# A change to a kernel

A Trainium2 kernel in raw Bass. Each change is traced through the code before it is run; then its result is given, and at the end why.

## The inputs

From the reference program:

~~~python
kernel_name = 'mk_gnn_resnorm_d4_gnn_r32_0fcd2e'
~~~

The reference program's inputs, by name, type and shape:

~~~text
x: float32 [3125, 128]
src: int32 [53125]
dst: int32 [53125]
edge_attr_64: float32 [53125, 64]
edge_weight: float32 [53125]
edge_weight1: float32 [53125, 1]
L0_gnn_W_lin: float32 [128, 128]
L0_gnn_b_lin: float32 [128]
L0_gnn_W_msg: float32 [128, 128]
L0_gnn_b_msg: float32 [128]
L0_gnn_W_upd: float32 [256, 128]
L0_gnn_b_upd: float32 [128]
L1_gnn_msg_W: float32 [2, 128, 257]
L1_gnn_msg_b: float32 [2, 128]
L1_gnn_gru_Wih: float32 [2, 384, 128]
L1_gnn_gru_Whh: float32 [2, 384, 128]
L1_gnn_gru_bih: float32 [2, 384]
L1_gnn_gru_bhh: float32 [2, 384]
L2_gnn_fw1: float32 [64, 128]
L2_gnn_fb1: float32 [128]
L2_gnn_fw2: float32 [128, 128]
L2_gnn_fb2: float32 [128]
L2_gnn_aw1: float32 [128, 128]
L2_gnn_ab1: float32 [128]
L2_gnn_aw2: float32 [128, 128]
L2_gnn_ab2: float32 [128]
L3_gnn_W1_l: float32 [128, 256]
L3_gnn_b1: float32 [256]
L3_gnn_W1_r: float32 [128, 256]
L3_gnn_W2_l: float32 [256, 128]
L3_gnn_b2: float32 [128]
L3_gnn_W2_r: float32 [256, 128]
~~~

## The kernel

This version passes the check below. Parts that the changes do not touch are left out, as marked.

~~~python
from contextlib import ExitStack
import concourse.bass as bass
from concourse import mybir
F32 = mybir.dt.float32
I32 = mybir.dt.int32
BF16 = mybir.dt.bfloat16
F16 = mybir.dt.float16
ALU = mybir.AluOpType
ACT = mybir.ActivationFunctionType
AX = mybir.AxisListType
P = 128
N_NODES = 3125
N_EDGES = 53125
D = 128
R = 64
NT = -(-N_NODES // P)
NP = NT * P
HALF = NP // 2
TE = 416
NB = NT + 1
G = 8
NS = -(-(TE + NB) // G) * G
REC = 132
NG = TE // G
SG = NS // G
U = 5
NO = NT // U
CT = 4
CW = CT * P
NC = -(-NT // CT)
KT = 4
TT = NS // KT
NPAIR = NC * NS
RING = 4
N_WEIGHTS = 26
EPS = 1e-5
PI = 3.141592653589793
CUTOFF = 5.0
EXP_AND_LN = "natural_log_exp_and_others"
assert RING & (RING - 1) == 0 and TT <= P and NS <= CW and CW <= 512 and HALF <= 2048
assert P * TE >= N_EDGES and NO * U == NT and NG % 2 == 0 and SG % 2 == 0
def build(nc, a, out):
    with ExitStack() as ctx:
        def sb(name, shape, dt=F32):
            return ctx.enter_context(nc.sbuf_tensor(name, shape, dt))
        def sem(name):
            return ctx.enter_context(nc.semaphore(name))
        def dram(name, shape, dt=F32):
            return nc.dram_tensor(name, shape, dt, kind="Internal").ap()
# ... lines 50 to 53 left out
        X = sb("X", [P, NT, REC])
        X2 = sb("X2", [P, NT, REC])
        RES = sb("RES", [P, NT, D])
        SIDE = sb("SIDE", [P, NB, D])
        BIG = sb("BIG", [P, U * NP])
# ... lines 59 to 63 left out
        def area(base, at, n, copies, dt=F32):
            v = base[:, at:at + n * copies]
            v = v.bitcast(dt) if dt != F32 else v
            return v.rearrange("p (c n) -> p c n", c=copies)
# ... lines 68 to 72 left out
        def edge_words(k, dt=F32):
            v = BIG[:, edge_at + k * TE:edge_at + (k + 1) * TE]
            return v.bitcast(dt) if dt != F32 else v
# ... lines 76 to 104 left out
        ident = sb("ident", [P, P])
        before = sb("before", [P, P])
        ones = sb("ones", [P, P])
        ones_t = sb("ones_t", [P, TE])
        iota_local = sb("iota_local", [P, CW], F16)
        tile_at_i = sb("tile_at_i", [P, KT], I32)
        tile_at = sb("tile_at", [P, KT])
# ... lines 112 to 133 left out
        H = G // 2
# ... lines 135 to 143 left out
        w_rest = area(BIG, 2 * G * P, TE, 2)
        row_in = area(BIG, 4 * G * P, H * P // 2, 2, BF16).rearrange("p c (k n) -> p c k n", k=H)
        bucket_in = area(BIG, 5 * G * P, H * NB // 2, 2, BF16).rearrange("p c (k b) -> p c k b", k=H)
        w_in = area(BIG, 6 * G * P, H * 3 * NB // 2, 2, BF16).rearrange("p c (k w b) -> p c k w b", k=H, w=3)
        fb2_rest = area(BIG, 7 * G * P, H * D, 2)[0:3]
        fb2_three = area(BIG, 8 * G * P, H * D // 2, 4, BF16)[0:3]
        smeta = sb("smeta", [P, NS, 4])
        col_f = sb("col_f", [P, NS])
        col_i = sb("col_i", [P, NS], I32)
        wsum3 = sb("wsum3", [P, NT])
        at = 2 * U * CW + RING * (CW + P) // 2
        row_c, col_c, iota_slot = [BIG[:, at + k * NS:at + (k + 1) * NS] for k in range(3)]
        at = at + 3 * NS
        row_t = area(BIG, at, KT * P // 2, 1, F16)[0:TT, 0, :]
        col_t = area(BIG, at + KT * P // 2, KT * P // 2, 1, F16)[0:TT, 0, :]
        col_next, col_valid, beyond = [BIG[0:TT, at + k * KT * P:at + (k + 1) * KT * P] for k in (1, 2, 3)]
        pair_hot = area(BIG, at + 4 * KT * P, KT * NS // 2, 2, F16)[0:TT].rearrange("p c (k n) -> p c k n", k=KT)
        many = sb("many", [TT, NC + 1, KT])
        member = sb("member", [TT, KT, NC + 1])
        start_hot = sb("start_hot", [TT, KT, NB])
        first = sb("first", [TT, KT])
        counted = sb("counted", [TT, KT])
        below_end = sb("below_end", [TT, KT, NT])
        members = sb("members", [TT, NC])
        chunk_ends = sb("chunk_ends", [TT, NC])
        chunk_starts = sb("chunk_starts", [TT, NC])
        chunk_starts_i = sb("chunk_starts_i", [TT, NC], I32)
        rank_a = sb("rank_a", [TT, KT, NC])
        pair_rank = sb("pair_rank", [TT, KT, NC])
        bounds_f = sb("bounds_f", [1, NC, NT])
        bounds = sb("bounds", [1, 1 + NC * NT], I32)
        pairs_up = sb("pairs_up", [1, 1], I32)
        ring_turns_i = sb("ring_turns_i", [1, 1], I32)
        pair_row = whole_side[:, 0:NPAIR + RING]
        pair_col = whole_x2[:, 0:NPAIR + RING]
        assert NPAIR + RING <= NB * D and NPAIR + RING <= NT * REC and at + 4 * KT * P + KT * NS <= U * NP
        stripe = area(BIG, 0, CW, U)
        turned = area(BIG, U * CW, CW, U)
        hot = area(BIG, 2 * U * CW, (CW + P) // 2, RING, BF16)
        deg_w = sb("deg_w", [P, NT, 2])
        rdeg = sb("rdeg", [P, NT])
# ... lines 185 to 198 left out
        PS = ctx.enter_context(nc.psum_tensor("PS", [P, 8, 512], F32))
        bank = [PS[:, k, :] for k in range(8)]
        flat = PS[:, :, :].rearrange("p k n -> p (k n)")
        made = {}
        def s(name):
            if name not in made:
                made[name] = sem(name)
            return made[name]
        def ge(eng, name, value):
            if not isinstance(value, int) or value > 0:
                eng.wait_ge(s(name), value)
        def rounds(eng, n, step):
            step(0)
            with eng.Fori(1, n) as o:
                step(o)
        def chunked(eng, step):
            step(0, 0)
            with eng.Fori(1, NO) as o:
                step(0, o)
            with eng.Fori(1, NC) as c:
                with eng.Fori(0, NO) as o:
                    step(c, o)
        def steps(eng, name, base=0):
            n = [base]
            def link(ins):
                n[0] = n[0] + 1
                ins.then_inc(s(name), 1)
                eng.wait_ge(s(name), n[0])
            return link
        def load(words, engine, low, high):
            return nc.values_load_multi_w_load_instructions(words, (engine,), min_val=low, max_val=high)[1]
        blk = ctx.enter_context(nc.Block())
        NORMED = ("L0", "L1b", "L2", "L3b")
        DENSE = ("L0", "L1a", "L1b", "L3a", "L3b")
        @blk.sync
        def _(sp):
# ... lines 235 to 243 left out
            def load_attr(o):
                for v in range(2):
                    g = 2 * o + v
                    ge(sp, "hidden_done", 2 * (g - 1))
                    sp.dma_start(attr[:, v, :], a["edge_attr"][:, bass.ds(g * (G * P), G * P)])\
                      .then_inc(s(f"attr_in{v}"), 16)
            sp.wait_ge(s("pos_ready"), 1)
            rounds(sp, NG // 2, load_attr)
            for v in range(2):
                sp.wait_ge(s(f"scattered{v}"), 16 * TE // 2)
            sp.dma_start(smeta[:, :, :], records.rearrange("(t p) f -> p t f", p=P)[:, :, D:REC])\
              .then_inc(s("smeta_in"), 16)
            def store(c, o):
                for u in range(U):
                    i = U * o + u
                    k = NT * c + i
                    sp.wait_ge(s("stripe_out"), k + 1)
                    sp.dma_start(by_dest[bass.ds(c * CT, CT), :, bass.ds(i * P, P)].rearrange("j p n -> p j n"),
                                 stripe[:, u, :].rearrange("p (j n) -> p j n", n=P)).then_inc(s(f"stripe_stored{u}"), 16)
                    sp.wait_ge(s("turned_out"), k + 1)
                    sp.dma_start(by_source[bass.ds(i, 1), :, bass.ds(c * CW, CW)].rearrange("o p n -> p (o n)"),
                                 turned[:, u, :]).then_inc(s(f"turned_stored{u}"), 16)
            chunked(sp, store)
            for u in range(U):
                sp.wait_ge(s(f"stripe_stored{u}"), 16 * NC * NO)
                sp.wait_ge(s(f"turned_stored{u}"), 16 * NC * NO)
            def stream(q):
                source = by_dest if DENSE[q].startswith("L3") else by_source
                def load_blocks(o):
                    for u in range(U):
                        i = U * o + u
                        ge(sp, "tile_sums", q * NT + i + 1 - U)
                        sp.dma_start(block[u], source[bass.ds(i, 1), :, 0:NP].rearrange("o p n -> p (o n)"))\
                          .then_inc(s(f"block_in{u}"), 16)
                rounds(sp, NO, load_blocks)
            for q in range(3):
# ... lines 280 to 282 left out
            def load_filters(o):
                for v in range(2):
                    g = 2 * o + v
                    ge(sp, "messages", g - 1)
                    sp.dma_start(filt[:, v, :, :],
                                 records.rearrange("(g k p) f -> g p k f", p=P, k=G)[bass.ds(g, 1)]
                                 .rearrange("o p k f -> p (o k) f")[:, :, 0:D])\
                      .then_inc(s(f"filter_in{v}"), 16)
# ... lines 291 to 294 left out
            sp.wait_ge(s("L3b_x"), NT)
            last = NT - 1
            sp.dma_start(out[0:last * P, :].rearrange("(j p) f -> p j f", p=P), X[:, 0:last, 0:D])\
              .then_inc(s("out_done"), 16)
# ... lines 299 to 302 left out
        def _(pool):
            pool.iota(iota_i, [[1, NP]], base=-HALF, channel_multiplier=0).then_inc(s("iota_set"), 1)
            pool.iota(tile_at_i[:, :], [[TT, KT]], base=0, channel_multiplier=1).then_inc(s("iota_set"), 1)
            pool.memset(ident[:, :], 0.0).then_inc(s("pool_filled"), 1)
            pool.memset(before[:, :], 1.0).then_inc(s("pool_filled"), 1)
            pool.wait_ge(s("pool_filled"), 2)
# ... lines 309 to 369 left out
            def log_part(c, w):
                act.wait_ge(s("mag_ready"), c + 1)
                act.activation(ex[:, w, :], mag[:, w, :], ACT.Exp).then_inc(s("ex_ready"), 1)
                act.wait_ge(s("ex_ready"), c + 1)
                act.activation(lg[:, w, :], ex[:, w, :], ACT.Ln, scale=0.5, bias=half[:, :]).then_inc(s("lg_ready"), 1)
            def filter_functions(o):
                for m in range(4):
                    c, w = 4 * o + m, m % 2
                    act.wait_ge(s("hidden_done"), c + 1)
                    ge(act, "soft_ready", c - 1)
                    act.activation(pre[:, w, :], bank[w], ACT.Identity, bias=fb1[:, :]).then_inc(s("pre_ready"), 1)
                    if m or not isinstance(o, int):
                        log_part(c - 1, 1 - w)
# ... lines 383 to 391 left out
            def out_turned(c, o, u):
                k = NT * c + U * o + u
                ge(act, f"turned_stored{u}", 16 * (NO * c + o))
                act.wait_ge(s("turned"), k + 1)
                act.activation(turned[:, u, :], bank[U + u % 3], ACT.Copy).then_inc(s("turned_out"), 1)
            def stripes(c, o):
                ends_at = load(bounds[0:1, bass.ds(NT * c + U * o + 1, U)], mybir.EngineType.Activation, 1, NPAIR)
                for u in range(U):
                    ge(act, f"stripe_stored{u}", 16 * (NO * c + o))
                    act.wait_ge(s("hot_used"), ends_at[u])
                    act.activation(stripe[:, u, :], bank[u], ACT.Copy).then_inc(s("stripe_out"), 1)
                    if u:
                        out_turned(c, o, u - 1)
                out_turned(c, o, U - 1)
            chunked(act, stripes)
            def each_tile(step):
                def five(o):
                    for u in range(U):
                        step(U * o + u)
                rounds(act, NO, five)
            def norm(layer):
                act.wait_ge(s("norm_var"), NORMED.index(layer) + 1)
                act.activation(std[:, :], var[:, 3, :], ACT.Sqrt, scale=0.25, bias=eps_t[:, :])\
                   .then_inc(s("norm_std"), 1)
            def l0(i):
                act.wait_ge(s("L0_turned"), i + 1)
                act.activation(t_s[:, 0:2 * D], bank[3][:, 0:2 * D], ACT.Copy).then_inc(s("L0_turned_out"), 1)
                act.activation(row_s[0:1, :], bank[3][0:1, 2 * D:3 * D], ACT.Copy).then_inc(s("L0_turned_out"), 1)
                act.wait_ge(s("L0_h"), i + 1)
                act.activation(h_s[:, 0:D], bank[4][:, 0:D], ACT.Identity, bias=b_lin[:, :]).then_inc(s("L0_h_out"), 1)
                act.activation(h_s[:, D:2 * D], bank[4][:, D:2 * D], ACT.Copy).then_inc(s("L0_h_out"), 1)
# ... lines 423 to 425 left out
                def step(i):
                    act.wait_ge(s(f"{layer}_turned"), i + 1)
                    act.activation(t_s[:, :], bank[3][:, 0:3 * D], ACT.Copy).then_inc(s(f"{layer}_turned_out"), 1)
                    act.activation(row_s[:, :], bank[3][0:2, 3 * D:4 * D], ACT.Copy)\
                       .then_inc(s(f"{layer}_turned_out"), 1)
                    act.wait_ge(s(f"{layer}_agg"), i + 1)
                    act.activation(h_s[:, 0:D], bank[4][:, 0:D], ACT.Copy).then_inc(s(f"{layer}_agg_out"), 1)
                    act.wait_ge(s(f"{layer}_gates_in"), i + 1)
                    ge(act, layer + ("_res" if layer == "L1b" else "_x"), i)
                    act.activation(gates[:, :], bank[5][:, 0:2 * D], ACT.Sigmoid).then_inc(s(f"{layer}_gates"), 1)
                    act.wait_ge(s(f"{layer}_new_in"), i + 1)
                    act.activation(g_t[:, 2, :], g_t[:, 1, :], ACT.Tanh).then_inc(s(f"{layer}_new"), 1)
# ... lines 438 to 442 left out
            def l2(o):
                act.wait_ge(s("L2_turned"), o + 1)
                act.activation(sum_t, flat[:, 4 * 512:4 * 512 + U * D], ACT.Copy).then_inc(s("L2_turned_out"), 1)
                act.wait_ge(s("L2_hidden"), o + 1)
                act.activation(apre, flat[:, 6 * 512:6 * 512 + U * D], ACT.Identity, bias=ab1[:, :])\
                   .then_inc(s("L2_pre"), 1)
                act.wait_ge(s("L2_mag"), o + 1)
                act.activation(aex, amag, ACT.Exp).then_inc(s("L2_ex"), 1)
                act.wait_ge(s("L2_ex"), o + 1)
                act.activation(alg, aex, ACT.Ln, scale=0.5, bias=half[:, :]).then_inc(s("L2_lg"), 1)
            rounds(act, NO, l2)
            norm("L2")
            def l3(i):
                act.wait_ge(s("L3a_turned"), i + 1)
                act.activation(t_s[:, 0:2 * D], bank[3][:, 0:2 * D], ACT.Copy).then_inc(s("L3a_turned_out"), 1)
                act.wait_ge(s("L3a_h"), i + 1)
                for c in range(2):
                    act.activation(h_s[:, c * D:(c + 1) * D], bank[4][:, c * D:(c + 1) * D], ACT.Relu,
                                   bias=b1[:, c:c + 1]).then_inc(s("L3a_h_out"), 1)
# ... lines 462 to 464 left out
        def _(dve):
# ... lines 466 to 480 left out
            def rank(b):
                link = steps(dve, "rank_steps", 5 * b)
                hot = onehot_all[:, bass.ds(b, 1), :].rearrange("p o t -> p (o t)")
                link(dve.tensor_scalar(hot, hi_f[:, :], iota_bucket[:, bass.ds(b, 1)], None, ALU.is_equal))
                link(dve.tensor_tensor_scan(scan, ones_t[:, :], hot, 0.0, ALU.mult, ALU.add))
                link(dve.tensor_tensor(picked, scan, hot, ALU.mult))
                link(dve.tensor_tensor(pos[:, :], pos[:, :], picked, ALU.add))
                link(dve.tensor_copy(counts[:, bass.ds(b, 1)], scan[:, TE - 1:TE]))
# ... lines 489 to 538 left out
            def scale_filter(c, m):
                w, v = m % 2, m // 2
                if w == 0:
                    ge(dve, f"scattered{v}", (16 * G) * ((c - m) // 4) if isinstance(c, int) else (c - m) * (4 * G))
                    dve.sem_inc(s("dve_turns"), 1)
                    dve.tensor_copy(rec[:, v, :, D:REC], meta[:, bass.ds(c * H, G), :]).then_inc(s("rec_data"), 1)
                dve.wait_ge(s("filter_done"), c + 1)
                dve.tensor_tensor(rec[:, v, w * H:(w + 1) * H, 0:D],
                                  bank[2 + w].rearrange("p (k f) -> p k f", k=H),
                                  cut[:, bass.ds(c * H, H)].unsqueeze(2).to_broadcast([P, H, D]),
                                  ALU.mult).then_inc(s("rec_filter"), 1)
            def softplus(c, w):
                dve.wait_ge(s("lg_ready"), c + 1)
                ge(dve, "filter_done", c - 1)
                dve.scalar_tensor_tensor(soft[:, w, :], pre[:, w, :], 0.0, lg[:, w, :], ALU.max, ALU.add)\
                   .then_inc(s("soft_ready"), 1)
            def filter_vectors(o):
                for m in range(4):
# ... lines 557 to 562 left out
                    dve.tensor_tensor(row_in[:, w, :, :], iota_one16[:, :].unsqueeze(1).to_broadcast([P, H, P]),
                                      meta[:, bass.ds(c * H, H), 0:1].to_broadcast([P, H, P]), ALU.is_equal)\
                       .then_inc(s("weights_placed"), 1)
                    dve.tensor_tensor(bucket_in[:, w, :, :], iota_bucket[:, 0:NB].unsqueeze(1).to_broadcast([P, H, NB]),
                                      hi_f[:, bass.ds(c * H, H)].unsqueeze(2).to_broadcast([P, H, NB]), ALU.is_equal)\
# ... lines 568 to 570 left out
                    dve.wait_ge(s("buckets_in"), c + 1)
                    dve.tensor_tensor(w_in[:, w, :, :, :], bucket_in[:, w, :, :].unsqueeze(2).to_broadcast([P, H, 3, NB]),
                                      w_part[:, bass.ds(c * H, H), 0:3].unsqueeze(3).to_broadcast([P, H, 3, NB]),
                                      ALU.mult).then_inc(s("weights_placed"), 1)
                    if m > 1 or not isinstance(o, int):
                        scale_filter(c - 2, (m - 2) % 4)
            rounds(dve, NG // 2, filter_vectors)
            softplus(2 * NG - 1, 1)
            scale_filter(2 * NG - 2, 2)
            scale_filter(2 * NG - 1, 3)
            dve.wait_ge(s("weights_summed"), 2 * NG)
            link(dve.tensor_copy(deg_w[:, :, 0], bank[4][:, 0:NT]))
            link(dve.tensor_tensor(wsum3[:, :], deg_w[:, :, 0], bank[4][:, NB:NB + NT], ALU.add))
            link(dve.tensor_tensor(deg_w[:, :, 0], wsum3[:, :], bank[4][:, 2 * NB:2 * NB + NT], ALU.add))
            link(dve.tensor_copy(iota_slot, iota_i[:, HALF:HALF + NS]))
            link(dve.memset(bucket_of[:, :], 0.0))
            for b in range(NB - 1):
                link(dve.scalar_tensor_tensor(bucket_of[:, :], iota_slot, ends[:, b:b + 1], bucket_of[:, :],
                                              ALU.is_ge, ALU.add))
            link(dve.tensor_copy(bucket_i[:, :], bucket_of[:, :]))
            for t in range(2):
                link(dve.tensor_tensor(gate_bias[:, t, 0:2 * D], b_ih[:, t, 0:2 * D], b_hh[:, t, 0:2 * D], ALU.add))
                link(dve.tensor_copy(gate_bias[:, t, 2 * D:3 * D], b_ih[:, t, 2 * D:3 * D]))
                link(dve.tensor_copy(gate_bias[:, t, 3 * D:4 * D], b_hh[:, t, 2 * D:3 * D]))
            for k in range(KT):
                link(dve.tensor_scalar(start_hot[:, k, :], starts[0:TT, :], tile_at[0:TT, k:k + 1], None, ALU.is_equal))
                link(dve.tensor_scalar(below_end[:, k, :], ends[0:TT, 0:NT], tile_at[0:TT, k:k + 1], None, ALU.is_gt))
            link(dve.tensor_reduce(first[:, :], start_hot[:, :, :], AX.X, ALU.max))
            link(dve.tensor_scalar(counted[:, :], tile_at[0:TT, :], starts[0:TT, NT:NT + 1], None, ALU.is_lt))
            link(dve.memset(many[:, :, :], 0.0))
            dve.wait_ge(s("smeta_in"), 16)
            link(dve.tensor_copy(row_c, smeta[:, :, 0]))
            dve.tensor_copy(col_c, smeta[:, :, 1]).then_inc(s("slots_split"), 1)
            dve.tensor_copy(col_i[:, :], smeta[:, :, 1]).then_inc(s("slot_tables"), 1)
            dve.wait_ge(s("slots_turned"), 1)
            link(dve.tensor_copy(row_t, bank[0][0:TT, :]))
            link(dve.tensor_scalar(col_t, bank[1][0:TT, :], -float(HALF), None, ALU.add))
            link(dve.tensor_scalar(col_next, bank[1][0:TT, :], 1.0, None, ALU.add))
            link(dve.scalar_tensor_tensor(col_valid, row_t, 0.0, col_next, ALU.is_gt, ALU.mult))
            for c in range(NC):
                link(dve.tensor_scalar(beyond, col_valid, float(c * CW), None, ALU.is_gt))
                link(dve.tensor_reduce(many[:, c, :], beyond.rearrange("p (k n) -> p k n", k=KT), AX.X, ALU.add))
            link(dve.tensor_tensor(member[:, :, 0:NC].rearrange("p k c -> p c k"), many[:, 0:NC, :],
                                   many[:, 1:NC + 1, :], ALU.is_gt))
            link(dve.tensor_tensor(member[:, :, 0:NC], member[:, :, 0:NC],
                                   first[:, :].unsqueeze(2).to_broadcast([TT, KT, NC]), ALU.max))
            link(dve.tensor_tensor(member[:, :, 0:NC], member[:, :, 0:NC],
                                   counted[:, :].unsqueeze(2).to_broadcast([TT, KT, NC]), ALU.mult))
            dve.memset(bounds[:, 0:1], 0).then_inc(s("members_ready"), 1)
            dve.wait_ge(s("pairs_ranked"), 1)
            link(dve.tensor_copy(members[:, :], bank[2][0:TT, 32:32 + NC]))
            link(dve.tensor_tensor_scan(chunk_ends[:, :], ones_t[0:TT, 0:NC], members[:, :], 0.0, ALU.mult, ALU.add))
            link(dve.tensor_tensor(chunk_starts[:, :], chunk_ends[:, :], members[:, :], ALU.subtract))
            link(dve.tensor_copy(chunk_starts_i[:, :], chunk_starts[:, :]))
            link(dve.tensor_tensor(bounds_f[:, :, :], bank[3][0:1, 0:NC * NT].rearrange("p (c i) -> p c i", c=NC),
                                   chunk_starts[0:1, :].unsqueeze(2).to_broadcast([1, NC, NT]), ALU.add))
            link(dve.tensor_copy(bounds[:, 1:1 + NC * NT], bounds_f[:, :, :].rearrange("p c i -> p (c i)")))
            link(dve.tensor_scalar(pairs_up[:, :], chunk_ends[0:1, NC - 1:NC], float(RING - 1), None, ALU.add))
            link(dve.tensor_scalar(ring_turns_i[:, :], pairs_up[:, :], RING.bit_length() - 1, None, ALU.arith_shift_right))
            link(dve.memset(pair_row[:, NPAIR:], 0.0))
            link(dve.memset(pair_col[:, NPAIR:], 0.0))
            link(dve.scalar_tensor_tensor(rank_a[:, :, :], bank[2][0:TT, 0:32].rearrange("p (k c) -> p k c", k=KT)[:, :, 0:NC],
                                          1.0, member[:, :, 0:NC], ALU.add, ALU.mult))
            dve.tensor_scalar(pair_rank[:, :, :], rank_a[:, :, :], -1.0, None, ALU.add).then_inc(s("bounds_ready"), 1)
            dve.wait_ge(s("bounds_ready"), 1)
            begins = load(chunk_starts_i[0:1, :], mybir.EngineType.DVE, 0, NPAIR - NS)
            def pair_cols(c):
                dve.wait_ge(s("pairs_listed"), c + 1)
                ge(dve, "pair_cols_out", c)
                dve.tensor_scalar(pair_col[:, bass.ds(begins[c], NS)], bank[5 + 2 * (c % 2)][:, 0:NS],
                                  float(HALF - c * CW), None, ALU.add).then_inc(s("pair_cols_out"), 1)
            for c in range(NC):
                ge(dve, "pairs_listed", c - 1)
                for k in range(KT):
                    dve.tensor_scalar(pair_hot[:, c % 2, k, :], iota_local[0:TT, 0:NS], pair_rank[:, k, c:c + 1], None,
                                      ALU.is_equal).then_inc(s("pairs_hot"), 1)
                if c:
                    pair_cols(c - 1)
            pair_cols(NC - 1)
            dve.wait_ge(s("pair_cols_out"), NC)
            dve.wait_ge(s("pair_rows_out"), NC)
            def one_hots(o):
                for r in range(RING):
                    q = RING * o + r
                    ge(dve, "hot_used", q - (RING - 1))
                    dve.tensor_scalar(hot[:, r, 0:CW], iota_local[:, :], pair_col[:, bass.ds(q, 1)], None, ALU.is_equal)\
                       .then_inc(s("hot_ready"), 1)
                    dve.tensor_scalar(hot[:, r, CW:CW + P], iota_one16[:, :], pair_row[:, bass.ds(q, 1)], None,
                                      ALU.is_equal).then_inc(s("hot_ready"), 1)
            one_hots(0)
            ring_turns = load(ring_turns_i[0:1, :], mybir.EngineType.DVE, NC * NT // RING, NPAIR // RING + 1)[0]
            with dve.Fori(1, ring_turns) as o:
                one_hots(o)
            dve.wait_ge(s("stripe_out"), NC * NT)
            def tile_of(T, i):
                return T[:, bass.ds(i, 1), 0:D].rearrange("p o f -> p (o f)")
            def statistics(i):
                return dve.bn_stats(stats[:, bass.ds(i, 1), :].rearrange("p o f -> p (o f)"), tile_of(RES, i))
            def norm(layer):
                n = NORMED.index(layer)
                link = steps(dve, "norm_steps", 6 * n)
                link(dve.tensor_tensor(var[:, 0, :], stats[:, :, 1], stats[:, :, 4], ALU.subtract))
                link(dve.tensor_tensor(var[:, 1, :], var[:, 0, :], var[:, 0, :], ALU.mult))
# ... lines 674 to 679 left out
                link(dve.reciprocal(rstd[:, :], std[:, :]))
                with dve.Fori(0, NO) as o:
                    for u in range(U):
                        i = U * o + u
# ... lines 684 to 687 left out
                def five(o):
                    for u in range(U):
                        i = U * o + u
                        dve.wait_ge(s("tile_sums"), DENSE.index(layer) * NT + i + 1)
                        if finish:
                            ge(dve, f"{layer}_res", i)
                        step(i, bank[u % 3])
                        if finish and (u or not isinstance(o, int)):
                            statistics(i - 1).then_inc(s(f"{layer}_stats"), 1)
# ... lines 697 to 703 left out
            def l0(i, sums):
                link = steps(dve, "L0_steps", 5 * i)
                link(dve.tensor_copy(x_s[:, :], tile_of(X, i)))
                link(dve.tensor_copy(deg_w[:, bass.ds(i, 1), 1], sums[:, D:D + 1]))
                link(dve.tensor_scalar(dcol[:, 0:1], sums[:, D:D + 1], 1.0, None, ALU.max))
                link(dve.reciprocal(dcol[:, 1:2], dcol[:, 0:1]))
                link(dve.tensor_tensor(dcol[:, 2:3], sums[:, D:D + 1], dcol[:, 1:2], ALU.mult))
                dve.tensor_scalar(y_s[:, :], sums[:, 0:D], dcol[:, 1:2], None, ALU.mult).then_inc(s("L0_taken"), 1)
                dve.wait_ge(s("L0_update"), i + 1)
                dve.scalar_tensor_tensor(tile_of(RES, i), bank[5][:, 0:D], 0.0, tile_of(X, i), ALU.max, ALU.add)\
                   .then_inc(s("L0_res"), 1)
# ... lines 715 to 744 left out
            def add_sums(g, v):
                dve.wait_ge(s("group_summed"), g + 1)
                buckets = load(bucket_i[0:1, bass.ds(g * G, G)], mybir.EngineType.DVE, 0, NB - 1)
                for k, b in enumerate(buckets):
                    t = g * G + k
                    part = bank[2 * v + k // H][:, (k % H) * D:(k % H + 1) * D]
                    dve.tensor_tensor(tile_of(SIDE, b), tile_of(SIDE, b), part, ALU.add).then_inc(s("sums_added"), 1)
                    dve.wait_ge(s("sums_added"), t + 1)
# ... lines 753 to 767 left out
            def l2(o):
                ge(dve, "L2_turned", o)
                dve.tensor_copy(sum_s.rearrange("p (j f) -> p j f", j=U), SIDE[:, bass.ds(o * U, U), :])\
                   .then_inc(s("L2_sums"), 1)
                dve.wait_ge(s("L2_pre"), o + 1)
                dve.scalar_tensor_tensor(amag, apre, -1.0, apre, ALU.mult, ALU.min).then_inc(s("L2_mag"), 1)
                dve.wait_ge(s("L2_lg"), o + 1)
                dve.scalar_tensor_tensor(asp, apre, 0.0, alg, ALU.max, ALU.add).then_inc(s("L2_soft"), 1)
                dve.wait_ge(s("L2_update"), o + 1)
                dve.tensor_tensor(RES[:, bass.ds(o * U, U), :], flat[:, 4 * 512:4 * 512 + U * D]
                                  .rearrange("p (j f) -> p j f", j=U), X[:, bass.ds(o * U, U), 0:D], ALU.add)\
                   .then_inc(s("L2_res"), 1)
# ... lines 780 to 785 left out
            def l3a(i, sums):
                link = steps(dve, "L3a_steps", 3 * i)
                link(dve.tensor_copy(x_s[:, :], tile_of(X, i)))
                link(dve.tensor_scalar(dcol[:, 0:1], sums[:, D:D + 1], 1.0, None, ALU.max))
                link(dve.reciprocal(rdeg[:, bass.ds(i, 1)], dcol[:, 0:1]))
                dve.tensor_scalar(y_s[:, :], sums[:, 0:D], rdeg[:, bass.ds(i, 1)], None, ALU.mult)\
                   .then_inc(s("L3a_taken"), 1)
                dve.wait_ge(s("L3a_update"), i + 1)
                dve.tensor_copy(tile_of(X2, i), bank[5][:, 0:D]).then_inc(s("L3a_x"), 1)
                dve.tensor_copy(tile_of(SIDE, i), bank[5][:, D:2 * D]).then_inc(s("L3a_x"), 1)
            each_tile("L3a", l3a, finish=False)
            dve.wait_ge(s("L3a_x"), 2 * NT)
            def l3b(i, sums):
                dve.scalar_tensor_tensor(y_s[:, :], sums[:, 0:D], rdeg[:, bass.ds(i, 1)], tile_of(SIDE, i),
                                         ALU.mult, ALU.add).then_inc(s("L3b_taken"), 1)
                dve.wait_ge(s("L3b_taken"), i + 1)
                dve.tensor_tensor(tile_of(RES, i), y_s[:, :], tile_of(X, i), ALU.add).then_inc(s("L3b_res"), 1)
            each_tile("L3b", l3b)
        @blk.tensor
        def _(pe):
# ... lines 806 to 815 left out
            def second(c, m):
                w = m % 2
                pe.wait_ge(s("soft_ready"), c + 1)
                ge(pe, "rec_filter", c - 1)
                pe.matmul(bank[2 + w], ones16[:, :], fb2_parts[:, :], start=True, stop=False)
                for k in range(H):
                    last = pe.matmul(bank[2 + w][:, k * D:(k + 1) * D], soft[:, w, k * P:(k + 1) * P], fw2[:, :],
                                     start=False, stop=(k == H - 1))
                last.then_inc(s("filter_done"), 1)
            def filters(o):
                for m in range(4):
                    c, w, v = 4 * o + m, m % 2, m // 2
                    if w == 0:
                        pe.wait_ge(s(f"attr_in{v}"), 16 * (o + 1))
                    ge(pe, "pre_ready", c - 1)
                    pe.matmul(bank[w], fw1[:, :], attr[:, v, w * H * P:(w + 1) * H * P], start=True, stop=True)\
                      .then_inc(s("hidden_done"), 1)
                    if m > 1 or not isinstance(o, int):
                        second(c - 2, m)
                    pe.wait_ge(s("weights_placed"), 2 * c + 2)
                    for k in range(H):
                        last = pe.matmul(bank[4][:, 0:3 * NB], row_in[:, w, k, :],
                                         w_in[:, w, k, :, :].rearrange("p w b -> p (w b)"),
                                         start=(isinstance(c, int) and c == 0 and k == 0), stop=True,
                                         skip_group_check=True)
                    last.then_inc(s("weights_summed"), 1)
            rounds(pe, NG // 2, filters)
            second(2 * NG - 2, 2)
            second(2 * NG - 1, 3)
            pe.wait_ge(s("rec_filter"), 2 * NG)
            pe.wait_ge(s("slots_split"), 1)
            for k in range(KT):
                pe.transpose(bank[0][0:TT, k * P:(k + 1) * P], row_c[:, k * TT:(k + 1) * TT], ident[:, :])
                last = pe.transpose(bank[1][0:TT, k * P:(k + 1) * P], col_c[:, k * TT:(k + 1) * TT], ident[:, :])
            last.then_inc(s("slots_turned"), 1)
            pe.wait_ge(s("members_ready"), 1)
            for k in range(KT):
                for before_k in range(k):
                    pe.matmul(bank[2][0:TT, 8 * k:8 * k + NC], ones[0:TT, 0:TT], member[:, before_k, 0:NC],
                              start=(before_k == 0), stop=False)
                pe.matmul(bank[2][0:TT, 8 * k:8 * k + NC], before[0:TT, 0:TT], member[:, k, 0:NC],
                          start=(k == 0), stop=True)
            for k in range(KT):
                pe.matmul(bank[2][0:TT, 32:32 + NC], ones[0:TT, 0:TT], member[:, k, 0:NC],
                          start=(k == 0), stop=(k == KT - 1))
            for c in range(NC):
                for k in range(KT):
                    last = pe.matmul(bank[3][0:1, c * NT:(c + 1) * NT], member[:, k, c:c + 1], below_end[:, k, :],
                                     start=(k == 0), stop=(k == KT - 1))
            last.then_inc(s("pairs_ranked"), 1)
            for c in range(NC):
                pe.wait_ge(s("pairs_hot"), KT * (c + 1))
                ge(pe, "pair_rows_out", c - 1)
                ge(pe, "pair_cols_out", c - 1)
                for of, to in ((row_t, bank[4 + 2 * (c % 2)]), (col_t, bank[5 + 2 * (c % 2)])):
                    for k in range(KT):
                        last = pe.matmul(to[:, 0:NS], of[:, k * P:(k + 1) * P], pair_hot[:, c % 2, k, :],
                                         start=(k == 0), stop=(k == KT - 1))
                last.then_inc(s("pairs_listed"), 1)
            pe.wait_ge(s("pair_rows_out"), NC)
            pe.wait_ge(s("pair_cols_out"), NC)
            def count(q, u, starting):
                r = q % RING
                pe.wait_ge(s("hot_ready"), 2 * q + 2)
                pe.matmul(bank[u], hot[:, bass.ds(r, 1), CW:CW + P].rearrange("p o n -> p (o n)"),
                          hot[:, bass.ds(r, 1), 0:CW].rearrange("p o n -> p (o n)"),
                          start=starting, stop=True, skip_group_check=True).then_inc(s("hot_used"), 1)
            def turn(c, o, u):
                k = NT * c + U * o + u
                pe.wait_ge(s("stripe_out"), k + 1)
                ge(pe, "turned_out", k - 1)
                for j in range(CT):
                    last = pe.transpose(bank[U + u % 3][:, j * P:(j + 1) * P], stripe[:, u, j * P:(j + 1) * P],
                                        ident[:, :])
                last.then_inc(s("turned"), 1)
            def buckets(c, o):
                cuts = load(bounds[0:1, bass.ds(NT * c + U * o, U + 1)], mybir.EngineType.PE, 0, NPAIR)
                for u in range(U):
                    ge(pe, "stripe_out", NT * c + U * (o - 1) + u + 1)
                    count(cuts[u], u, True)
                    with pe.Fori(cuts[u] + 1, cuts[u + 1]) as q:
                        count(q, u, False)
                    if u:
                        turn(c, o, u - 1)
                turn(c, o, U - 1)
            chunked(pe, buckets)
            pe.wait_ge(s("turned_out"), NC * NT)
            def dense(q, x, width, stages):
                layer = DENSE[q]
                cuts = [NT * k // (len(stages) + 1) for k in range(len(stages) + 2)]
                def five(o):
                    for u in range(U):
# ... lines 908 to 910 left out
                        for k in range(len(stages) + 1):
                            for j in range(cuts[k], cuts[k + 1]):
                                last = pe.matmul(bank[u % 3][:, 0:width], block[u][:, j * P:(j + 1) * P],
                                                 x[:, j, 0:width], start=(j == 0), stop=(j == NT - 1),
                                                 skip_group_check=True)
                            if k < len(stages) and (u or not isinstance(o, int)):
                                stages[k](i - 1)
                        last.then_inc(s("tile_sums"), 1)
                rounds(pe, NO, five)
                for stage in stages:
                    stage(NT - 1)
            def tile_of(T, i):
                return T[:, bass.ds(i, 1), 0:D].rearrange("p o f -> p (o f)")
            def l0_turn(i):
                pe.wait_ge(s("L0_taken"), i + 1)
                pe.transpose(bank[3][:, 0:D], y_s[:, :], ident[:, :])
                pe.transpose(bank[3][:, D:2 * D], x_s[:, :], ident[:, :])
                pe.transpose(bank[3][0:1, 2 * D:3 * D], dcol[:, 2:3], ident[:, :]).then_inc(s("L0_turned"), 1)
            def l0_hidden(i):
                pe.wait_ge(s("L0_turned_out"), 2 * i + 2)
                pe.matmul(bank[4][:, 0:D], W_lin[:, :], t_s[:, D:2 * D], start=True, stop=True)
                pe.matmul(bank[4][:, D:2 * D], W_msg[:, :], t_s[:, 0:D], start=True, stop=False)
                pe.matmul(bank[4][:, D:2 * D], b_msg[:, :], row_s[0:1, :], start=False, stop=True)\
                  .then_inc(s("L0_h"), 1)
            def l0_update(i):
                pe.wait_ge(s("L0_h_out"), 2 * i + 2)
                ge(pe, "L0_res", i)
                pe.matmul(bank[5][:, 0:D], h_s[:, 0:D], W_upd[:, 0, :], start=True, stop=False)
                pe.matmul(bank[5][:, 0:D], h_s[:, D:2 * D], W_upd[:, 1, :], start=False, stop=False)
                pe.matmul(bank[5][:, 0:D], ones[0:1, :], b_upd[:, :], start=False, stop=True)\
                  .then_inc(s("L0_update"), 1)
            pe.wait_ge(s("x_in"), 16)
            dense(0, X, D + 1, [l0_turn, l0_hidden, l0_update])
            def l1(layer, t, x):
                def turn(i):
                    pe.wait_ge(s(f"{layer}_taken"), i + 1)
                    pe.transpose(bank[3][:, 0:D], y_s[:, :], ident[:, :])
                    pe.transpose(bank[3][:, D:2 * D], dx[:, :], ident[:, :])
                    pe.transpose(bank[3][:, 2 * D:3 * D], x_s[:, :], ident[:, :])
                    pe.transpose(bank[3][0:2, 3 * D:4 * D], dcol[:, 0:2], ident[:, :]).then_inc(s(f"{layer}_turned"), 1)
                def aggregate(i):
                    pe.wait_ge(s(f"{layer}_turned_out"), 2 * i + 2)
                    pe.matmul(bank[4][:, 0:D], W_a[:, t, :], t_s[:, 0:D], start=True, stop=False)
                    pe.matmul(bank[4][:, 0:D], W_b[:, t, :], t_s[:, D:2 * D], start=False, stop=False)
                    pe.matmul(bank[4][:, 0:D], wc_b[:, t, :], row_s[:, :], start=False, stop=True)\
                      .then_inc(s(f"{layer}_agg"), 1)
                def gate(i):
                    pe.wait_ge(s(f"{layer}_agg_out"), i + 1)
                    ge(pe, f"{layer}_new_in", i)
                    b5, xt = bank[5], t_s[:, 2 * D:3 * D]
                    pe.matmul(b5[:, 0:3 * D], h_s[:, 0:D], W_ih[:, t, :], start=True, stop=False,
                              skip_group_check=True)
                    pe.matmul(b5[:, 0:2 * D], xt, W_hh[:, t, 0:2 * D], start=False, stop=False, skip_group_check=True)
                    pe.matmul(b5[:, 3 * D:4 * D], xt, W_hh[:, t, 2 * D:3 * D], start=False, stop=False,
                              skip_group_check=True)
                    pe.matmul(b5[:, :], ones[0:1, :], gate_bias[:, t, :], start=False, stop=True,
                              skip_group_check=True).then_inc(s(f"{layer}_gates_in"), 1)
                return [turn, aggregate, gate]
            pe.wait_ge(s("L0_x"), NT)
# ... lines 970 to 972 left out
            def sum_groups(o):
                for v in range(2):
                    g = 2 * o + v
                    pe.wait_ge(s("rows_hot"), g + 1)
                    pe.wait_ge(s("messages"), g + 1)
                    ge(pe, "sums_added", G * (g - 1))
                    for k in range(G):
                        last = pe.matmul(bank[2 * v + k // H][:, (k % H) * D:(k % H + 1) * D], row_f[:, v, k, :],
                                         msg[:, v, k, :], start=True, stop=True)
                    last.then_inc(s("group_summed"), 1)
            rounds(pe, SG // 2, sum_groups)
            pe.wait_ge(s("sums_added"), NS)
            def l2(o):
                pe.wait_ge(s("L2_sums"), o + 1)
                ge(pe, "L2_res", o)
                for u in range(U):
                    last = pe.transpose(flat[:, 4 * 512 + u * D:4 * 512 + (u + 1) * D], sum_s[:, u * D:(u + 1) * D],
                                        ident[:, :])
                last.then_inc(s("L2_turned"), 1)
                pe.wait_ge(s("L2_turned_out"), o + 1)
                pe.matmul(bank[6], aw1[:, :], sum_t[:, 0:512], start=True, stop=True)
# ... lines 994 to 996 left out
                for u in range(U):
                    to = flat[:, 4 * 512 + u * D:4 * 512 + (u + 1) * D]
                    pe.matmul(to, asp[:, u * D:(u + 1) * D], aw2[:, :], start=True, stop=False)
                    last = pe.matmul(to, ones[0:1, :], ab2[:, :], start=False, stop=True)
                last.then_inc(s("L2_update"), 1)
            rounds(pe, NO, l2)
            def l3_turn(i):
                pe.wait_ge(s("L3a_taken"), i + 1)
                pe.transpose(bank[3][:, 0:D], y_s[:, :], ident[:, :])
                pe.transpose(bank[3][:, D:2 * D], x_s[:, :], ident[:, :]).then_inc(s("L3a_turned"), 1)
            def l3_hidden(i):
                pe.wait_ge(s("L3a_turned_out"), i + 1)
                for c in range(2):
                    pe.matmul(bank[4][:, c * D:(c + 1) * D], W1_l[:, c * D:(c + 1) * D], t_s[:, 0:D],
                              start=True, stop=False)
                    last = pe.matmul(bank[4][:, c * D:(c + 1) * D], W1_r[:, c * D:(c + 1) * D], t_s[:, D:2 * D],
                                     start=False, stop=True)
                last.then_inc(s("L3a_h"), 1)
            def l3_update(i):
                pe.wait_ge(s("L3a_h_out"), 2 * i + 2)
                ge(pe, "L3a_x", 2 * i)
                pe.matmul(bank[5][:, 0:2 * D], h_s[:, 0:D], W2[:, 0, :], start=True, stop=False)
                pe.matmul(bank[5][:, 0:2 * D], h_s[:, D:2 * D], W2[:, 1, :], start=False, stop=False)
                pe.matmul(bank[5][:, 0:2 * D], ones[0:1, :], b2[:, :], start=False, stop=True)\
                  .then_inc(s("L3a_update"), 1)
# ... lines 1022 to 1025 left out
def kernel(x, src, dst, edge_attr_64, edge_weight, edge_weight1, L0_gnn_W_lin, L0_gnn_b_lin, L0_gnn_W_msg,
# ... lines 1027 to 1032 left out
    def padded(v, rows, fill=0):
        v = np.asarray(v)
        out = np.full((rows, *v.shape[1:]), fill, v.dtype)
        out[:v.shape[0]] = v
        return out
# ... lines 1038 to 1042 left out
    laid = {
# ... lines 1044 to 1053 left out
        "fb2": np.tile(np.asarray(L2_gnn_fb2), (3, G // 2)),
# ... lines 1055 to 1061 left out
    for name, v in laid.items():
        v = np.ascontiguousarray(v)
        arrays["in_" + name] = v
        given[name] = nc.dram_tensor("in_" + name, v.shape, mybir.dt.from_np(v.dtype), kind="ExternalInput").ap()
    out = nc.dram_tensor("out", (N_NODES, D), F32, kind="ExternalOutput").ap()
# ... lines 1067 to 1070 left out
~~~

## The check

Each version is built for the chip and then run in the instruction-level simulator with its race detector on. The run must end, and the outputs must be finite and agree with the reference within bounds. A version can fail by a data race, a semaphore race, a deadlock, NaN or inf, wrong values, a read of memory that it has not written, or a refusal by the build. The simulator fills memory that was never written with NaN and refuses most reads of bytes that still belong to an earlier tile. The race detector takes semaphore waits and drains, with what follows from them, as order. Queue order serves between TensorE's matmuls and transposes, except in the row-tile case below; on another engine it does not order a compute instruction's write after an earlier compute instruction's read, whatever the distance. It also counts as data races, when nothing orders them, two engines on one PSUM bank and 32-partition quadrant, reads included; two matmuls from different row tiles of one tiling mode into one bank and quadrant; and two Pool instructions in which different Q7 cores both read or both write the same 16 partitions, the cores being counted from each operand's start partition. A wait on an engine's compute instruction covers its earlier compute instructions. Most reads of SBUF or PSUM bytes last written under another tensor's name are refused, padding included.

## Change 1, to the kernel above

~~~diff
--- before.py
+++ after.py
@@ -160,8 +160,11 @@
         pair_hot = area(BIG, at + 4 * KT * P, KT * NS // 2, 2, F16)[0:TT].rearrange("p c (k n) -> p c k n", k=KT)
         many = sb("many", [TT, NC + 1, KT])
         member = sb("member", [TT, KT, NC + 1])
-        start_hot = sb("start_hot", [TT, KT, NB])
-        first = sb("first", [TT, KT])
+        not_below_start = sb("not_below_start", [TT, KT, NT])
+        in_bucket = sb("in_bucket", [TT, KT, NT])
+        starts_t = sb("starts_t", [NB, 1])
+        first_hot = sb("first_hot", [NT, NS])
+        lacking = sb("lacking", [NT, NC])
         counted = sb("counted", [TT, KT])
         below_end = sb("below_end", [TT, KT, NT])
         members = sb("members", [TT, NC])
@@ -593,9 +596,9 @@
                 link(dve.tensor_copy(gate_bias[:, t, 2 * D:3 * D], b_ih[:, t, 2 * D:3 * D]))
                 link(dve.tensor_copy(gate_bias[:, t, 3 * D:4 * D], b_hh[:, t, 2 * D:3 * D]))
             for k in range(KT):
-                link(dve.tensor_scalar(start_hot[:, k, :], starts[0:TT, :], tile_at[0:TT, k:k + 1], None, ALU.is_equal))
+                link(dve.tensor_scalar(not_below_start[:, k, :], starts[0:TT, 0:NT], tile_at[0:TT, k:k + 1], None, ALU.is_le))
                 link(dve.tensor_scalar(below_end[:, k, :], ends[0:TT, 0:NT], tile_at[0:TT, k:k + 1], None, ALU.is_gt))
-            link(dve.tensor_reduce(first[:, :], start_hot[:, :, :], AX.X, ALU.max))
+            link(dve.tensor_tensor(in_bucket[:, :, :], below_end[:, :, :], not_below_start[:, :, :], ALU.mult))
             link(dve.tensor_scalar(counted[:, :], tile_at[0:TT, :], starts[0:TT, NT:NT + 1], None, ALU.is_lt))
             link(dve.memset(many[:, :, :], 0.0))
             dve.wait_ge(s("smeta_in"), 16)
@@ -613,10 +616,17 @@
             link(dve.tensor_tensor(member[:, :, 0:NC].rearrange("p k c -> p c k"), many[:, 0:NC, :],
                                    many[:, 1:NC + 1, :], ALU.is_gt))
             link(dve.tensor_tensor(member[:, :, 0:NC], member[:, :, 0:NC],
-                                   first[:, :].unsqueeze(2).to_broadcast([TT, KT, NC]), ALU.max))
-            link(dve.tensor_tensor(member[:, :, 0:NC], member[:, :, 0:NC],
                                    counted[:, :].unsqueeze(2).to_broadcast([TT, KT, NC]), ALU.mult))
-            dve.memset(bounds[:, 0:1], 0).then_inc(s("members_ready"), 1)
+            link(dve.memset(bounds[:, 0:1], 0))
+            link(dve.tensor_copy(starts_t[:, :], bank[2][0:NB, P:P + 1]))
+            dve.tensor_scalar(first_hot[:, :], iota_slot[0:NT, :], starts_t[0:NT, :], None, ALU.is_equal)\
+               .then_inc(s("members_ready"), 1)
+            dve.wait_ge(s("bucket_chunks"), 1)
+            dve.tensor_scalar(lacking[:, :], bank[3][0:NT, 0:NC], 0.0, None, ALU.is_equal).then_inc(s("lacking_ready"), 1)
+            dve.wait_ge(s("stand_ins"), 1)
+            dve.tensor_tensor(member[:, :, 0:NC], member[:, :, 0:NC],
+                              bank[2][0:TT, 0:32].rearrange("p (k c) -> p k c", k=KT)[:, :, 0:NC], ALU.max)\
+               .then_inc(s("members_ready"), 1)
             dve.wait_ge(s("pairs_ranked"), 1)
             link(dve.tensor_copy(members[:, :], bank[2][0:TT, 32:32 + NC]))
             link(dve.tensor_tensor_scan(chunk_ends[:, :], ones_t[0:TT, 0:NC], members[:, :], 0.0, ALU.mult, ALU.add))
@@ -653,8 +663,7 @@
                 for r in range(RING):
                     q = RING * o + r
                     ge(dve, "hot_used", q - (RING - 1))
-                    dve.tensor_scalar(hot[:, r, 0:CW], iota_local[:, :], pair_col[:, bass.ds(q, 1)], None, ALU.is_equal)\
-                       .then_inc(s("hot_ready"), 1)
+                    dve.tensor_scalar(hot[:, r, 0:CW], iota_local[:, :], pair_col[:, bass.ds(q, 1)], None, ALU.is_equal)
                     dve.tensor_scalar(hot[:, r, CW:CW + P], iota_one16[:, :], pair_row[:, bass.ds(q, 1)], None,
                                       ALU.is_equal).then_inc(s("hot_ready"), 1)
             one_hots(0)
@@ -822,6 +831,14 @@
                     last = pe.matmul(bank[2 + w][:, k * D:(k + 1) * D], soft[:, w, k * P:(k + 1) * P], fw2[:, :],
                                      start=False, stop=(k == H - 1))
                 last.then_inc(s("filter_done"), 1)
+            def sum_weights(c, w):
+                pe.wait_ge(s("weights_placed"), 2 * c + 2)
+                for k in range(H):
+                    last = pe.matmul(bank[4][:, 0:3 * NB], row_in[:, w, k, :],
+                                     w_in[:, w, k, :, :].rearrange("p w b -> p (w b)"),
+                                     start=(isinstance(c, int) and c == 0 and k == 0), stop=True,
+                                     skip_group_check=True)
+                last.then_inc(s("weights_summed"), 1)
             def filters(o):
                 for m in range(4):
                     c, w, v = 4 * o + m, m % 2, m // 2
@@ -830,25 +847,30 @@
                     ge(pe, "pre_ready", c - 1)
                     pe.matmul(bank[w], fw1[:, :], attr[:, v, w * H * P:(w + 1) * H * P], start=True, stop=True)\
                       .then_inc(s("hidden_done"), 1)
+                    if m or not isinstance(o, int):
+                        sum_weights(c - 1, 1 - w)
                     if m > 1 or not isinstance(o, int):
                         second(c - 2, m)
-                    pe.wait_ge(s("weights_placed"), 2 * c + 2)
-                    for k in range(H):
-                        last = pe.matmul(bank[4][:, 0:3 * NB], row_in[:, w, k, :],
-                                         w_in[:, w, k, :, :].rearrange("p w b -> p (w b)"),
-                                         start=(isinstance(c, int) and c == 0 and k == 0), stop=True,
-                                         skip_group_check=True)
-                    last.then_inc(s("weights_summed"), 1)
             rounds(pe, NG // 2, filters)
+            sum_weights(2 * NG - 1, 1)
             second(2 * NG - 2, 2)
             second(2 * NG - 1, 3)
             pe.wait_ge(s("rec_filter"), 2 * NG)
             pe.wait_ge(s("slots_split"), 1)
             for k in range(KT):
                 pe.transpose(bank[0][0:TT, k * P:(k + 1) * P], row_c[:, k * TT:(k + 1) * TT], ident[:, :])
-                last = pe.transpose(bank[1][0:TT, k * P:(k + 1) * P], col_c[:, k * TT:(k + 1) * TT], ident[:, :])
-            last.then_inc(s("slots_turned"), 1)
+                pe.transpose(bank[1][0:TT, k * P:(k + 1) * P], col_c[:, k * TT:(k + 1) * TT], ident[:, :])
+            pe.transpose(bank[2][0:NB, P:2 * P], starts[:, :], ident[:, :]).then_inc(s("slots_turned"), 1)
             pe.wait_ge(s("members_ready"), 1)
+            for k in range(KT):
+                last = pe.matmul(bank[3][0:NT, 0:NC], in_bucket[:, k, :], member[:, k, 0:NC], start=(k == 0), stop=(k == KT - 1))
+            last.then_inc(s("bucket_chunks"), 1)
+            pe.wait_ge(s("lacking_ready"), 1)
+            for k in range(KT):
+                last = pe.matmul(bank[2][0:TT, 8 * k:8 * k + NC], first_hot[:, k * TT:(k + 1) * TT], lacking[:, :],
+                                 start=True, stop=True)
+            last.then_inc(s("stand_ins"), 1)
+            pe.wait_ge(s("members_ready"), 2)
             for k in range(KT):
                 for before_k in range(k):
                     pe.matmul(bank[2][0:TT, 8 * k:8 * k + NC], ones[0:TT, 0:TT], member[:, before_k, 0:NC],
@@ -876,7 +898,7 @@
             pe.wait_ge(s("pair_cols_out"), NC)
             def count(q, u, starting):
                 r = q % RING
-                pe.wait_ge(s("hot_ready"), 2 * q + 2)
+                pe.wait_ge(s("hot_ready"), q + 1)
                 pe.matmul(bank[u], hot[:, bass.ds(r, 1), CW:CW + P].rearrange("p o n -> p (o n)"),
                           hot[:, bass.ds(r, 1), 0:CW].rearrange("p o n -> p (o n)"),
                           start=starting, stop=True, skip_group_check=True).then_inc(s("hot_used"), 1)
@@ -893,8 +915,9 @@
                 for u in range(U):
                     ge(pe, "stripe_out", NT * c + U * (o - 1) + u + 1)
                     count(cuts[u], u, True)
-                    with pe.Fori(cuts[u] + 1, cuts[u + 1]) as q:
-                        count(q, u, False)
+                    with pe.If(cuts[u] + 1 < cuts[u + 1]):
+                        with pe.Fori(cuts[u] + 1, cuts[u + 1]) as q:
+                            count(q, u, False)
                     if u:
                         turn(c, o, u - 1)
                 turn(c, o, U - 1)
~~~

### Trace

1. Hunks in order, with NT=25, NB=26, NC=7, NS=448, KT=4, TT=112, NG=52, RING=4, NPAIR=3136.
   - SBUF names: `start_hot`, `first` go; `not_below_start`, `in_bucket`, `starts_t`, `first_hot`, `lacking` come.
   - DVE: start masks become `starts <= tile`, and `in_bucket` is a product.
   - DVE: `first` no longer enters `member`; `starts_t`, `first_hot`, `lacking` and a late max into `member` do. Semaphores `members_ready` (now 2), `bucket_chunks`, `lacking_ready`, `stand_ins`; banks 2 and 3.
   - DVE `one_hots`: the first write loses its `hot_ready` increment.
   - PE: `sum_weights` is split out and runs one step late; bank 4.
   - PE: a transpose of `starts` into bank 2 columns 128..255, and the two new matmul sets.
   - PE `count` waits `q + 1`; the inner loop gains `pe.If`.

2. Space: out go 416+16 bytes a partition, in come 400+400+4+1792+28, so about +2.2 KB. Printed large tensors (X, X2, RES, SIDE, BIG) make about 116 KB; the rest is partly left out, so no total is formed.

3. Masks. `starts[0:TT, 0:NT]` against `tile_at[...]` with `is_le` gives start <= slot; `below_end` gives end > slot. Each is under `link`, which waits before the product reads. All operands but the `tile_at` scalar are [112, 25] or [112, 4, 25] in SBUF, from partition 0. Every element of `in_bucket` is written before PE reads it, since `members_ready` is raised later on DVE.

4. Does the late `sum_weights` lose a start flag or a buffer? Trip o=0: m=0 skips; m=1 runs `sum_weights(0, 0)` with c an int 0, so k=0 has start=True on bank 4. m=2 gives (1,1), m=3 gives (2,0). Trip o=1, m=0 gives c-1 = 3 with `1 - w` = 1, odd as it must be. The last loop step gives 102, then `sum_weights(2 * NG - 1, 1)` is 103 in buffer 1. That is 104 increments, and DVE waits `weights_summed` 2*NG = 104.

5. Can the delay deadlock? PE at step c waits `weights_placed` 2c, which DVE gives in its step c-1. DVE's step c-1 printed tail `scale_filter(c - 3)` needs `filter_done` c-2, which PE gives at step c-1. PE's `second(c - 2)` then needs `soft_ready` c-1. The DVE lines around the refill waits are left out (filter_vectors); with two buffers, a refill at c needs the sum of c-2, which PE issues in step c-1, ahead of `second(c - 3)`. In fact `scale_filter(c - 3)` at DVE step c-1 waits for that very `second(c - 3)`, issued after the sum of c-2, and matmuls complete in order as the Trainium skill's TensorE page states. So from c = 3 on the reuse of `row_in` and `w_in` at c follows from a printed wait too.

6. Transpose of `starts`: output 26 partitions by 128 columns, fp32. Bank 2 was last read by `scale_filter`; `pe.wait_ge(s("rec_filter"), 2 * NG)` closes that. `slots_split` is a later DVE increment than every earlier DVE step, and so covers a `starts` written there; the writing line is left out. `starts` is read at 128 partitions where earlier printed reads used 112; its sister `ends` is used at full height in `bucket_of`.

7. `starts_t` takes column 128 of bank 2 after `slots_turned`, when PE is parked on `members_ready` 1. It is linked, so `first_hot` sees it. `iota_slot` sits in BIG words 7296..7743; `row_t` starts at 7744 and `col_next` at 8256, so nothing overwrote it. Its values are 0..447 because iota starts at -1600 and the slice starts at 1600. `first_hot` becomes [25, 448], one per bucket start.

8. Bucket counts. PE waits `members_ready` 1, then `in_bucket[:, k, :]` [112, 25] by `member` [112, 7] accumulates over four k into bank 3 [25, 7], start at k=0 only. Bank 3's earlier readers are closed by `rec_filter`. DVE waits `bucket_chunks` 1, then compares to zero into `lacking`.

9. Stand-ins: `first_hot[:, 112k:112k+112]` by `lacking`, K=25, output [112, 7] at columns 8k. Each has start=True; the Trainium skill's PSUM page says that clears bits, not data, so the four single matmuls do not spoil each other. Slot p+112k matches `tile_at`. A 25-row contraction may be a smaller row tile, but all four share the tile, and the other writes to bank 2 are separated by semaphores both ways.

10. Could DVE's max into `member` race with PE reads? PE's reads precede `bucket_chunks`, which DVE waited. DVE then waits `stand_ins`, reads one PSUM input, columns 8k..8k+6 only, all just written, and raises `members_ready` to 2. PE waits 2 before writing banks 2 and 3 again, which also covers the `lacking` read. The two increments of `members_ready` are ordered by the PE round trip.

11. Meaning. Each bucket and chunk now has at least one member: a true one or the bucket's first slot. The stand-in's columns miss the chunk, so its one-hot is zero. Thus `cuts[u+1] - cuts[u]` >= 1 and `count(cuts[u], u, True)` always starts its own pair. Pairs are at least 175, (175+3)>>2 = 44, within the load bound of 43. An empty bucket would lend its own first slot: also a member with a harmless extra pair. The maximum only falls from before.

12. Halved `hot_ready`. For q=0, PE waits 1, raised by the second DVE write; a wait covers the engine's earlier instruction, so `hot[:, r, 0:CW]` is finished. At q=4, DVE waits `hot_used` 1 before overwriting slot 0. A middle q and the last follow the same counts.

13. Padding pairs: up to three extra ring entries are written past the total, and the total has changed. Could they meet the block loads into BIG? SP's waits on stores do not name them, and the lines that place `block` and start the streams are left out. The entries themselves read zeros listed by the last chunk, or the memset tail, so they are written memory. This stays open, unaltered in code but dependent on the total modulo 4.

14. `pe.If` guards only the extra counts: with one pair the body is skipped, with two it runs once. No DVE or ACT wait depends on the branch: `hot_used` still totals the pairs.

15. Weighing: no printed line gives a certain fault. The riskiest new access is DVE's in-place max on `member` from bank 2, closed by `dve.wait_ge(s("stand_ins"), 1)` and `pe.wait_ge(s("members_ready"), 2)`. What remains is the padding writes and the unseen height of `starts`. The forecast is a pass.

Verdict before the run: it passes the check (chance of passing: 77 in 100).

### Result

The version failed with a data race.

~~~text
RaceCondition: Single-core race (core 0)
WRITE(BIG) without proper synchronization with prior op WRITE(BIG) which is DVE instruction #2160, but this WRITE is only synchronized with DVE instructions through #2159. The current op is SDMA packets on HWDGE queue of SP (qSPDynamicHW) engines 0,1,2,3,4,5,6,7,8,9,10,11,12,13,14,15 (#417 on engine 0).
Prior Instruction I-2685 : DVE TensorScalarPtr out=[dt.bfloat16@BIG_set+11520:[[32000, 128], [1, 512]]] in=[dt.float16@iota_local_set:[[512, 128], [1, 512]], dt.float32@X2_set:R[DVE_tmp_2690][[3300, 128], [1, 1]]] op0=AluOpType.is_equal reverse0=False op1=AluOpType.bypass reverse1=False apply_transpose=False is_tensor_scalar_addr=False is_scalar_tensor_tensor=False is_tensor_tensor_scan=False negate_second_output=False 
Current Instruction I-343 :  SP DMACopy out=[dt.float32@BIG_set+3200:[[16000, 128], [1, 3200]]] in=[dt.float32@by_source_set+458752:[[3584, 128], [1, 3200]]] queue=qSPDynamicHW mode=Copy oob_is_err=True cce_op=AluOpType.bypass single_packet=False ant_dge_precooked=True  update:S[block_in1]+=16
~~~

## Trying a fix

Step 13 found it. DVE #2160 writes BIG slot 2 of `hot`, words 5760 to 6015; SP's `block_in1` load covers 3200 to 6399, ordered only through #2159. SP must wait for a DVE instruction after the ring loop, before any block load.

~~~diff
--- before.py
+++ after.py
@@ -271,4 +271,5 @@
                 sp.wait_ge(s(f"stripe_stored{u}"), 16 * NC * NO)
                 sp.wait_ge(s(f"turned_stored{u}"), 16 * NC * NO)
+            sp.wait_ge(s("ring_written"), 1)
             def stream(q):
                 source = by_dest if DENSE[q].startswith("L3") else by_source
@@ -671,4 +672,5 @@
             with dve.Fori(1, ring_turns) as o:
                 one_hots(o)
+            dve.memset(pairs_up[:, :], 0).then_inc(s("ring_written"), 1)
             dve.wait_ge(s("stripe_out"), NC * NT)
             def tile_of(T, i):
~~~

The memset follows every ring write on DVE, so its increment covers the padding slots whatever the total modulo 4. `pairs_up` was last read under `link`, so overwriting it is safe. The padding turns wait for at most the total minus one uses, so no deadlock arises. One semaphore is added. The remaining risk is a fault in the new member counts or in left-out lines that the race hid; a pass is likely. Chance of passing: 88 in 100.

The patched version passed the check.

The run confirms that SP's missing order after the last ring writes was the fault; it was in the simulator, and the patched version was not run on a chip. The patch cures the fault and gives up only SP's overlap with the padding writes. "SP must wait for a DVE instruction after the ring loop" is too strict: waiting for the last padding writes' own `hot_ready` increments would also give the order. The two hunks were tested together.

## Why change 1 failed

The rule is the check's race rule: SP's overwrite of bytes that DVE wrote needs a wait that covers those writes. SP's order with DVE ran back through `stripe_stored`, `stripe_out` and `hot_used` to `hot_ready`, and so ended at the last real pair.

The passing kernel has the same gap. Likely its pair total was a multiple of RING, which leaves no padding slot to write; that total is not shown. The change drops a bucket's first slot from each chunk where it has no columns and another slot already serves, and so can alter the total; in the failing run the order ended at slot 1 of the ring, so slots 2 and 3 were padding.

On a chip a late padding write could corrupt the block, but these writes are released about three pairs before the last stripe finishes; whether they ever land late is unclear.

The trace in hindsight. Step 13 asked the right question, "Could they meet the block loads into BIG?", saw that "SP's waits on stores do not name them", and then left it open; step 15 forecast a pass regardless. The printed lines could carry it further: `hot` fills words 5120..6399, `BIG` is `[P, U * NP]`, and `load_blocks` writes U blocks of NP words, which leaves little room to avoid the ring. On the first trip of q = 0, `q * NT + i + 1 - U` is at most 0. Step 12 checked `hot_ready` only for pairs that `count` consumes. The zeros of step 13 are not what `pair_col` holds: `pair_cols` adds `float(HALF - c * CW)`, which is -1472 for the last chunk. The entries are still written memory. The total's change in step 11 was the thing to join to this: it can end a lucky multiple of RING.

Step 11 also says that each difference of `cuts` is at least 1 and, for an empty bucket, that the extra pair is harmless. An empty bucket still has its own first slot as a member, so the two claims agree; no run shows such a bucket.

To carry over. When a change alters a data-dependent count that a ring rounds up, trace the padding writes, which no consumer waits for, to whoever next reuses their bytes, and require a wait that covers them.
